# A change to a kernel

A Trainium2 kernel in raw Bass. Each change is traced through the code before it is run; then its result is given, and at the end why.

## The kernel

This version passes the check below. Parts that the changes do not touch are left out, as marked.

~~~python
from contextlib import ExitStack
import numpy as np
import concourse.bass as bass
from concourse import mybir
F32 = mybir.dt.float32
F32R = mybir.dt.float32r
ALU = mybir.AluOpType
ACT = mybir.ActivationFunctionType
AX = mybir.AxisListType
B, C, SIDE = 8, 128, 32
N = SIDE * SIDE
P = 128
HALF = 512
TILES = N // P
# ... lines 15 to 17 left out
TAPS = 7
NK = TAPS * TAPS
KEPS = 1e-8
NZ = 7
CH = 16 * NZ
NF = (NK + 1) // 2
UA = 2 * CH + 2 * NF
UB = 4 * NZ
UR = UA + TILES * UB
UO = CH
def ana_cols(t):
    def pair(k):
        return 2 * UA + UB * (2 * k + 1)
    own = min(t, TILES - 1 - t)
# ... lines 32 to 37 left out
UW = sum(2 * UA + UB * (2 * k + 1) for k in range(TILES // 2))
# ... lines 39 to 41 left out
T_END = T_COS + N
K_MID, K_LO, K_ROWS = 32, 64, 96
# ... lines 44 to 50 left out
ML_P2, ML_P = 0, 1
ML_ABS, ML_BIG = 3, 5
ML_TINY, ML_RB = 6, 7
ML_S, ML_A = 8, 10
ML_SQ, ML_N2, ML_NR = 12, 14, 15
ML_M, ML_D = 16, 17
# ... lines 57 to 59 left out
ML_UV = 25
ML_LAM, ML_L2 = 27, 28
ML_E, ML_K, ML_RS = 29, 30, 31
# ... lines 63 to 68 stand in the diff
    def rounded(v):
        bits = v.view(np.uint32)
# ... lines 71 to 74 left out
def shape_tables():
# ... lines 76 to 86 left out
        for row in range(SIDE):
# ... lines 88 to 93 left out
    centre = taps[:NF]
    for t in range(TILES):
        start, _, at = ana_cols(t)
        over = start + UO - at
        own = start + UA + UB * t if t < TILES // 2 else start
        for hl in range(4):
            hh = 4 * t + hl
            for w in range(SIDE):
                row = hl * SIDE + w
# ... lines 103 to 107 left out
    syn = np.zeros((P, T_END))
# ... lines 109 to 128 left out
    gam = np.zeros((K_ROWS, GAM + NK * NK))
# ... lines 130 to 134 left out
    for row in range(CH):
# ... lines 136 to 151 left out
    syn = np.concatenate([syn_hi[:, near], syn_lo[:, near], syn_hi[:, far], syn_lo[:, far]], 1)
# ... lines 153 to 155 left out
def attention_filter_kernel(nc, x, norm_w, norm_b, wq, bq, wk, bk, wv, bv, wp, bp, w1, b1, w2, b2,
# ... lines 157 to 159 left out
    with ExitStack() as ctx:
        def sb(name, shape, dt=F32):
            return ctx.enter_context(nc.sbuf_tensor(name, shape, dt))
# ... lines 163 to 166 left out
        def over(*groups):
            held = []
            for names in groups[:-1]:
                with ExitStack() as phase:
# ... lines 171 to 189 stand in the diff
             ("RTH", [P, 4 * P], F32R), ("RTL", [P, 4 * P], F32R),
             ("VTH", [P, 4 * P], F32R), ("VTL", [P, 4 * P], F32R),
# ... lines 192 to 215 left out
        MINUS_HALF, ONE = sb("MINUS_HALF", [P, 1]), sb("ONE", [P, 1])
        PLUS_HALF = sb("PLUS_HALF", [P, 1])
        UNUSED = sb("UNUSED", [P, 1])
        NMX, RS, RI = sb("NMX", [P, 2]), sb("RS", [P, 4]), sb("RI", [P, 4])
        W1, B1, W2 = sb("W1", [NK, HID]), sb("B1", [HID, 1]), sb("W2", [HID, 3])
        B2 = sb("B2", [NK, 3])
        C25, W1S, HIDV = sb("C25", [NF, B]), sb("W1S", [NF, HID]), sb("HIDV", [HID, B])
        ML = sb("ML", [NK, ML_END, B])
# ... lines 224 to 229 left out
        QI, KI, VI, RI_ = 0, 1, 2, 3
        def s_bank(t):
# ... lines 232 to 251 stand in the diff
        s = {n: sem(n) for n in names}
        block = ctx.enter_context(nc.Block())
# ... lines 254 to 271 left out
        def _(sp):
            sp.dma_start(MISC[:], misc).then_inc(s["d_misc"], 16)
            for i, w in ((0, wq), (1, wk), (4, wr)):
                sp.dma_start(WRAW[:, i, :], w).then_inc(s["d_w"], 16)
            sp.wait_ge(s["d_vec"], 16 * 6)
            sp.dma_start(W1[:], w1).then_inc(s["d_mlp"], 16)
            sp.dma_start(B1[:], b1.rearrange("(c a) -> c a", a=1)).then_inc(s["d_mlp"], 16)
            sp.dma_start(W2[:], w2).then_inc(s["d_mlp"], 16)
            sp.dma_start(B2[:], b2.rearrange("(a c) -> a c", a=1).broadcast_to([NK, 3]))\
                .then_inc(s["d_mlp"], 16)
# ... lines 282 to 291 stand in the diff
                    .then_inc(s["d_out"], 16)
            for h in range(2):
                half = slice(h * HALF, (h + 1) * HALF)
                sp.wait_ge(s["v_o"], 2 * (B - 1) + h + 1)
                sp.dma_start(out_v[:, B - 1, half], X[:, (B - 1) * N + h * HALF:][:, 0:HALF])\
                    .then_inc(s["d_out"], 16)
            sp.wait_ge(s["d_out"], 16 * (B + 1))
        @block.tensor
        def _(pe):
            def mm(o, a, b_, start, stop):
                return pe.matmul(o, a, b_, start=start, stop=stop)
            pe.wait_ge(s["d_misc"], 16)
# ... lines 304 to 383 left out
            def out_project(p, h, nxt):
# ... lines 385 to 403 left out
            def features(t, o):
                start, width, at = ana_cols(t)
                cols = slice(start, start + width)
                for n, (a, r) in enumerate(passes(XTH[:, t, :], XTL[:, t, :],
                                                  ANH[:, cols], ANL[:, cols])):
                    ins = pe.matmul(o[:, at:at + width], a, r, start=t == FIRST and n == 0,
                                    stop=t == LAST and n == 2, skip_group_check=True)
                return ins
            def analysis(p):
                pe.wait_ge(s["v_xl"], 2 * p + 2)
                pe.wait_ge(s["d_ana"], 32)
# ... lines 415 to 417 left out
            def rt(n):
                pe.wait_ge(s["g_rst"], 2 * n + 2)
                if n > 0:
                    pe.wait_ge(s["v_rtl"], n)
                else:
                    pe.wait_ge(s["v_lo"], 2 * TILES * B)
                for i, c in enumerate((1, 2, 3, 0)):
                    ins = pe.transpose(bank(4)[0:CH, i * P:(i + 1) * P],
                                       RST[:, c * CH:(c + 1) * CH], eye)
                ins.then_inc(s["p_rt"], 1)
            def r3(n):
# ... lines 429 to 435 stand in the diff
                    d_ = slice((2 + c) * P, (3 + c) * P)
                    for a, r in passes(SPH[0:CH, w], SPL[0:CH, w], RTH[0:CH, d_], RTL[0:CH, d_]):
                        ins = mm(bank(5)[:, 0:P], a, r, m == 0, m == 5)
                        m += 1
                ins.then_inc(s["p_r3"], 1)
            def v3(n):
# ... lines 442 to 450 stand in the diff
                    if i >= 2:
                        if i == 2:
                            pe.wait_ge(s["v_v3l"], n + 1)
                        w = slice(2 * P + (i - 2) * CH, 2 * P + (i - 1) * CH)
# ... lines 455 to 461 stand in the diff
                    pe.wait_ge(s["a_kbh"], n + 1)
                if n > 0:
                    pe.wait_ge(s["a_kh2"], 2 * n + h - 1)
                else:
                    pe.wait_ge(s["a_exp"], TILES * B)
                mm(bank(2 + h), KB[0:K_ROWS, :], COS[0:K_ROWS, h * HALF:(h + 1) * HALF],
                   True, True).then_inc(s["p_kh"], 1)
            def z(b, h):
                pe.wait_ge(s["v_vtl"], b + 1)
                pe.wait_ge(s["d_far"], 16)
                if b == 0 and h == 1:
                    pe.wait_ge(s["a_ur"], B + 1)
# ... lines 474 to 488 left out
            def mix(b, h, last=False):
                if last:
# ... lines 491 to 502 stand in the diff
                b0, b1 = BATCHES[g]
                for b in range(b0, b1):
                    ins = mm(o[0:NF, C25_AT + b - b0:C25_AT + b - b0 + 1],
                             R[:, b * UR + UO + 2 * CH + NF:b * UR + UO + UA],
                             MISC[:, M_MEAN:M_MEAN + 1], True, True)
                ins.then_inc(s["p_c25"], 1)
            def hidden(g, o):
                b0, b1 = BATCHES[g]
                pe.wait_ge(s["v_c25"], g + 1)
                mm(o[0:HID, HID_AT:HID_AT + b1 - b0], W1S[:], C25[:, b0:b1], True, True)\
                    .then_inc(s["p_hid"], 1)
            def parameters(g, o):
                b0, b1 = BATCHES[g]
                pe.wait_ge(s["v_hid"], g + 1)
                for j in range(3):
                    at = PAR_AT + j * (b1 - b0)
                    ins = mm(o[0:NK, at:at + b1 - b0], W2[:, j:j + 1].broadcast_to([HID, NK]),
                             HIDV[:, b0:b1], True, True)
                ins.then_inc(s["p_par"], 1)
            def kernel_sum(g, o):
                b0, b1 = BATCHES[g]
                pe.wait_ge(s["a_ex"], g + 1)
                mm(o[0:NK, SUM_AT:SUM_AT + b1 - b0], MISC[0:NK, M_ONES:M_ONES + NK],
                   ML[:, ML_K, b0:b1], True, True).then_inc(s["p_sum"], 1)
            def kernel_thirds(g, o):
                b0, b1 = BATCHES[g]
                pe.wait_ge(s["v_k"], g + 1)
                for n, w in enumerate((M_SEL, M_SELT)):
                    at = K3_AT + n * (b1 - b0)
                    ins = mm(o[0:K_ROWS, at:at + b1 - b0], MISC[0:NK, w:w + K_ROWS],
                             K[:, b0:b1], True, True)
                ins.then_inc(s["p_k3"], 1)
# ... lines 535 to 557 stand in the diff
                    pe.wait_ge(s["v_wl"], 1)
                    project(0, QI, "p_q", 0)
                    project(0, KI, "p_k", N)
                for t in range(TILES):
                    if prev and t == 0:
                        values(p, 0, 2)
                    if t >= 2:
                        pe.wait_ge(s["a_exp"], TILES * b + t - 1)
# ... lines 566 to 570 left out
                    if prev:
                        if t == 1:
# ... lines 573 to 576 left out
                            if not nxt:
                                parameters(0, bank(MISC_BANK))
# ... lines 579 to 585 stand in the diff
                            x1_transposes(p, 0)
                        if t == 4:
                            values(p, 1, 2)
                    else:
                        if t == 3:
                            pe.wait_ge(s["d_mlp"], 16 * 4)
# ... lines 592 to 594 left out
                    if t == 4:
                        if prev:
                            pe.wait_ge(s["v_xl"], 2 * p + 1)
# ... lines 598 to 615 left out
                if nxt:
                    pe.wait_ge(s["a_exp"], TILES * b + TILES - 1)
                    project(b + 1, QI, "p_q", 0)
                    pe.wait_ge(s["a_exp"], TILES * b + TILES)
                    project(b + 1, KI, "p_k", N)
                else:
                    pe.wait_ge(s["a_exp"], TILES * b + TILES - 1)
# ... lines 623 to 625 left out
                if not nxt:
# ... lines 627 to 700 stand in the diff
            act.dma_start(X[:, 0:N], x_v[0]).then_inc(s["d_x0"], 16)
            for i, w in ((3, wp), (2, wv)):
                act.dma_start(WRAW[:, i, :], w).then_inc(s["d_w2"], 16)
            for i, v in enumerate((norm_w, norm_b, bq, bk, bv, bp)):
                act.dma_start(VEC[:, i:i + 1], v.rearrange("(c a) -> c a", a=1))\
                    .then_inc(s["d_vec"], 16)
            act.wait_ge(s["g_one"], 2)
            act.wait_ge(s["g_zero"], 1)
            act.activation(UNUSED[:], ONE[:], ACT.Exp).then_inc(s["a_ur"], 1)
# ... lines 710 to 724 left out
            def out_hi(p, h, pv=PV_BANK):
                act.wait_ge(s["p_pv"], 2 * p + h + 1)
                act.activation(HNH[:, h * HALF:(h + 1) * HALF], bank(pv), ACT.Identity,
                               scale=GAO[:, 0:1]).then_inc(s["a_oh"], 1)
# ... lines 729 to 751 left out
            def misc_hi(dst, done, n, out_sem):
                act.wait_ge(s[done], n)
                act.activation(dst, bank(MISC_BANK).rearrange("p (j n) -> p j n", j=4), ACT.Copy)\
                    .then_inc(s[out_sem], 1)
# ... lines 756 to 761 left out
            def g_hi(n):
                act.wait_ge(s["v_gf"], n + 1)
                if n > 0:
                    act.wait_ge(s["p_vt"], n)
                act.activation(GH[0:CH, :], GF[0:CH, :], ACT.Copy).then_inc(s["a_gh"], 1)
            def g3_copy(n):
# ... lines 768 to 775 left out
            def khat_copy(n, h):
                act.wait_ge(s["p_kh"], 2 * n + h + 1)
                if n > 0:
                    act.wait_ge(s["g_kx"], 2 * n + h - 1)
                act.activation(KHAT[:, h * HALF:(h + 1) * HALF], bank(2 + h), ACT.Copy)\
                    .then_inc(s["a_kh2"], 1)
# ... lines 782 to 784 left out
            def z_hi(b, h):
                d_ = slice(h * HALF, (h + 1) * HALF)
                copy(ZH[:, d_], ZF[:, d_], "v_z", 2 * b + h + 1, "a_zh")
            def rt_hi(n):
                copy(RTH[0:CH, :], bank(4, HALF, CH), "p_rt", n + 1, "a_rth")
# ... lines 790 to 793 left out
            def vt_hi(n):
                copy(VTH[0:CH, :], bank(6, HALF, CH), "p_vt", n + 1, "a_vth")
            def magnitudes(g):
                b0, b1 = BATCHES[g]
# ... lines 798 to 808 stand in the diff
                b0, b1 = BATCHES[g]
                act.wait_ge(s["v_ex"], g + 1)
                act.activation(ML[:, ML_K, b0:b1], ML[:, ML_E, b0:b1], ACT.Exp, scale=-1.0)\
                    .then_inc(s["a_ex"], 1)
            def k3_hi(g, o):
                b0, b1 = BATCHES[g]
                act.wait_ge(s["p_k3"], g + 1)
                act.activation(K3[:].rearrange("p (g b) -> p g b", g=2)[:, :, b0:b1],
                               o[0:K_ROWS, K3_AT:K3_AT + 2 * (b1 - b0)]
                               .rearrange("p (g b) -> p g b", g=2), ACT.Copy)\
                    .then_inc(s["a_k3"], 1)
            def features_copy(p, bank_):
                act.wait_ge(s["p_u"], p + 1)
                act.activation(R[:, bass.ds(p * UR, UR)], bank(bank_, UR), ACT.Copy)\
                    .then_inc(s["a_ur"], 1)
# ... lines 824 to 863 left out
            def tail(p):
                et_hi(p, 7)
                out_hi(p, 0)
                k_hi(0)
# ... lines 868 to 919 stand in the diff
            TT, TS, STT = dve.tensor_tensor, dve.tensor_scalar, dve.scalar_tensor_tensor
# ... lines 921 to 959 left out
            mb = bank(MISC_BANK)
# ... lines 961 to 1002 left out
            def et_lo(b, t):
# ... lines 1004 to 1006 left out
                for k in range(2):
                    dve.wait_ge(s["a_hi"], 2 * (TILES * b + t) + k + 1)
                    part = (slice(None), h, slice(4 * k, 4 * k + 4), slice(i * P, (i + 1) * P))
                    TT(etl[part], bank(ET_BANK + k).rearrange("p (j n) -> p j n", j=4),
                       eth[part].bitcast(F32), ALU.subtract).then_inc(s["v_lo"], 1)
            def misc_lo(lo, hi, done, n, out_sem):
                dve.wait_ge(s[done], n)
                TT(lo, bank(MISC_BANK).rearrange("p (j n) -> p j n", j=4), hi.bitcast(F32),
                   ALU.subtract).then_inc(s[out_sem], 1)
# ... lines 1016 to 1021 left out
            def residual(p, h):
                dve.wait_ge(s["p_op"], 2 * p + h + 1)
                dve.wait_ge(s["v_bv"], p + 1)
                dve.wait_ge(s["g_x1"], 2 * p + 1)
                STT(out=T[:, h * HALF:(h + 1) * HALF], in0=bank(MISC_BANK),
                    scalar=BV[:, bass.ds(p, 1)], in1=X[:, bass.ds(p * N + h * HALF, HALF)],
                    op0=ALU.add, op1=ALU.add).then_inc(s["v_x1"], 1)
# ... lines 1029 to 1031 left out
            def g_full(n):
# ... lines 1033 to 1040 left out
            def g_lo(n):
                dve.wait_ge(s["v_gf"], n + 1)
                lo(GL[0:CH, :], GF[0:CH, :], GH[0:CH, :], "a_gh", n + 1, "v_gl")
            def rt_lo(n):
                lo(RTL[0:CH, :], bank(4, HALF, CH), RTH[0:CH, :], "a_rth", n + 1, "v_rtl")
# ... lines 1046 to 1049 left out
            def z_sum(b, h):
                d_ = slice(h * HALF, (h + 1) * HALF)
                dve.wait_ge(s["p_z"], 2 * b + h + 1)
                dve.wait_ge(s["g_kx"], 2 * b + h + 1)
                if b > 0:
                    dve.wait_ge(s["g_zl"], 2 * b + h - 1)
                TT(ZF[:, d_], bank(h), KX[:, d_], ALU.add).then_inc(s["v_z"], 1)
            def z_lo_last(h):
                d_ = slice(h * HALF, (h + 1) * HALF)
                lo(ZL[:, d_], ZF[:, d_], ZH[:, d_], "a_zh", 2 * (B - 1) + h + 1, "v_zl")
# ... lines 1060 to 1066 stand in the diff
                dve.wait_ge(s["a_ur"], b1 + 1)
                TT(fr, fr, fr, ALU.mult).then_inc(s["v_m2"], 1)
                dve.wait_ge(s["v_m2"], 2 * g + 1)
                TT(fr[:, :, 0:NF], fr[:, :, 0:NF], fr[:, :, NF:2 * NF], ALU.add)\
                    .then_inc(s["v_m2"], 1)
            def centre_copy(g, o):
                b0, b1 = BATCHES[g]
                dve.wait_ge(s["p_c25"], g + 1)
                dve.tensor_copy(C25[:, b0:b1], o[0:NF, C25_AT:C25_AT + b1 - b0])\
                    .then_inc(s["v_c25"], 1)
            def hidden_relu(g, o):
                b0, b1 = BATCHES[g]
                dve.wait_ge(s["p_hid"], g + 1)
                TS(HIDV[:, b0:b1], o[0:HID, HID_AT:HID_AT + b1 - b0], B1[:, 0:1], 0.0,
                   ALU.add, ALU.max).then_inc(s["v_hid"], 1)
            ml = [0]
            def small(ins):
                ml[0] += 1
                ins.then_inc(s["v_ml"], 1)
            def settle():
                dve.wait_ge(s["v_ml"], ml[0])
            def params(g, o):
                b0, b1 = BATCHES[g]
# ... lines 1090 to 1104 stand in the diff
                if part == 1:
                    small(STT(out=m(ML_ABS, 2), in0=m(ML_P, 2), scalar=-1.0, in1=m(ML_P, 2),
# ... lines 1107 to 1113 left out
                    small(dve.reciprocal(m(ML_RB), m(ML_RB)))
                    settle()
# ... lines 1116 to 1135 stand in the diff
                    settle()
                    small(TT(m(ML_SC, 2), m(ML_GE, 2), wide(ML_D, 2), ALU.mult))
# ... lines 1138 to 1142 left out
                    small(TT(m(ML_SC), m(ML_SC), m(ML_SGN), ALU.mult))
                    settle()
# ... lines 1145 to 1151 stand in the diff
                    small(STT(out=m(ML_UV + 1), in0=m(ML_SC), scalar=y_, in1=m(ML_UV + 1),
                              op0=ALU.mult, op1=ALU.add))
# ... lines 1154 to 1159 left out
                elif part == 5:
                    small(dve.reciprocal(m(ML_LAM, 2), m(ML_LAM, 2)))
                    small(TT(m(ML_UV, 2), m(ML_UV, 2), wide(ML_RN, 2), ALU.mult))
# ... lines 1163 to 1172 stand in the diff
                small(dve.reciprocal(rs, rs))
                settle()
                TT(K[:, b0:b1], ML[:, ML_K, b0:b1], rs, ALU.mult).then_inc(s["v_k"], 1)
            def k3_lo(g, o):
                b0, b1 = BATCHES[g]
                k3 = K3[K_LO:K_ROWS, :].rearrange("p (g b) -> p g b", g=2)[:, :, b0:b1]
                lo(k3, o[K_LO:K_ROWS, K3_AT:K3_AT + 2 * (b1 - b0)]
                   .rearrange("p (g b) -> p g b", g=2), k3, "a_k3", g + 1, "v_k3")
            def g_columns(g, o):
                b0, b1 = BATCHES[g]
                nb = b1 - b0
                dve.wait_ge(s["p_g1"], g + 1)
                for k in range(2):
                    dve.tensor_copy(GC.rearrange("p (b c) -> p c b", b=B)
                                    [:, k * 2 * NZ:(k + 1) * 2 * NZ, b0:b1],
                                    o[0:CH, G_AT:G_AT + 4 * NZ * nb]
                                    .rearrange("p (c b) -> p c b", b=2 * nb)
                                    [:, :, k * nb:(k + 1) * nb]).then_inc(s["v_g1"], 1)
            def g3_columns(g, o):
                b0, b1 = BATCHES[g]
                nb = b1 - b0
                at = G_AT + 4 * NZ * nb
                dve.wait_ge(s["p_g3"], g + 1)
                dve.tensor_copy(G3C[0:NK, :].rearrange("p (b c) -> p c b", b=B)[:, :, b0:b1],
                                o[0:NK, at:at + NK * nb].rearrange("p (c b) -> p c b", b=nb))\
                    .then_inc(s["v_g3"], 1)
            def image(b, cur, prev, nxt):
                p = b - 1
                mb = bank(MISC_BANK)
                if not nxt:
                    magnitudes_squared(0)
                if not prev:
# ... lines 1205 to 1223 stand in the diff
                        misc_lo(XTL[:, 0:4, :], XTH[:, 0:4, :], "a_xh", 2 * p + 1, "v_xl")
                    if t == 6:
# ... lines 1226 to 1233 left out
                    if not nxt and t == 1:
                        hidden_relu(0, mb)
                    if prev and t == 1:
# ... lines 1237 to 1242 stand in the diff
                    if nxt and t == 5:
                        group_norm_b(b + 1, MISC_BANK)
# ... lines 1245 to 1275 left out
            def tail(p):
                u = bank(LAST_U_BANK)
# ... lines 1278 to 1305 stand in the diff
                if i == 1:
                    hidden_relu(1, o)
                if i == 3:
                    kernel_norm(1, o)
# ... lines 1310 to 1326 stand in the diff
                    kernel_chain(1, 4)
                if i == 3:
                    k3_lo(1, o)
                if more:
                    vt_lo(i + 1)
                if i == 1:
# ... lines 1333 to 1343 stand in the diff
            pool.memset(MINUS_HALF[:], -0.5).then_inc(s["g_one"], 1)
            pool.memset(ONE[:], 1.0).then_inc(s["g_one"], 1)
            pool.memset(PLUS_HALF[:], 0.5).then_inc(s["g_one"], 1)
            pool.memset(UNUSED[:], 0.0).then_inc(s["g_zero"], 1)
            pool.memset(GAO[:], 1.0).then_inc(s["g_x1"], 1)
            pool.wait_ge(s["g_one"], 1)
            def rstd(n):
                pool.wait_ge(s["v_gn"], 6 * n + 3)
                TT(GD[:], GS[:], MINUS_HALF[:], ALU.pow).then_inc(s["g_gn"], 1)
# ... lines 1353 to 1368 left out
            def keep_x1(p, h):
                pool.wait_ge(s["v_x1"], 2 * p + h + 1)
                pool.tensor_copy(X[:, bass.ds(p * N + h * HALF, HALF)],
                                 T[:, h * HALF:(h + 1) * HALF]).then_inc(s["g_x1"], 1)
# ... lines 1373 to 1388 left out
            def angle_root(g):
                b0, b1 = BATCHES[g]
                pool.wait_ge(s["g_one"], 3)
                pool.wait_ge(s["v_n2"], g + 1)
                TT(ML[:, ML_NR, b0:b1], ML[:, ML_N2, b0:b1],
                   PLUS_HALF[0:NK, :].broadcast_to([NK, b1 - b0]), ALU.pow)\
                    .then_inc(s["g_nr"], 1)
# ... lines 1396 to 1400 left out
            def image(b, cur, prev, nxt):
                p = b - 1
                for t in range(TILES):
# ... lines 1404 to 1411 left out
                    if nxt and t == 5:
                        rstd(b + 1)
# ... lines 1414 to 1446 stand in the diff
                if more > 2:
# ... lines 1448 to 1469 left out
~~~

## The check

Each version is built for the chip and then run in the instruction-level simulator with its race detector on. The run must end, and the outputs must be finite and agree with the reference within bounds. A version can fail by a data race, a semaphore race, a deadlock, NaN or inf, wrong values, a read of memory that it has not written, or a refusal by the build. The simulator fills memory that was never written with NaN and refuses most reads of bytes that still belong to an earlier tile.

## Change 1, to the kernel above

~~~diff
--- before.py
+++ after.py
@@ -63,6 +63,7 @@
 ML_END = 32
 GAM = 2 * NZ * CH
 BATCHES = ((0, B - 2), (B - 2, B))
+SMALL = 35
 S_U = 2 * (2 * P + 2 * CH)
 S_END = S_U + 4 * HALF
 def parts(a):
@@ -171,19 +172,22 @@
                     held += [phase.enter_context(nc.sbuf_tensor(*n)) for n in names]
             return held + [sb(*n) for n in groups[-1]]
         XTF, COS = over([("XTF", [P, N], F32)], [("COS", [P, N], F32R)])
+        ANHF, ANLF, ANH, ANL = over([("ANHF", [P, UW], F32), ("ANLF", [P, UW], F32)],
+                                    [("ANH", [P, UW], F32R), ("ANL", [P, UW], F32R)])
         HNH, HNL = sb("HNH", [P, N], F32R), sb("HNL", [P, N], F32R)
         VH, VL = sb("VH", [P, TILES, P], F32R), sb("VL", [P, TILES, P], F32R)
         XTH, XTL = sb("XTH", [P, TILES, P], F32R), sb("XTL", [P, TILES, P], F32R)
         R = sb("R", [P, B * UR])
-        ANH, ANL = sb("ANH", [P, UW], F32R), sb("ANL", [P, UW], F32R)
         MISC = sb("MISC", [P, M_END])
-        (E, QH, QL, KH, KL, ETH, ETL,
+        (E, QH, QL, KH, KL, ETH, ETL, SYF, _, GAMF,
          SY, RST, GC, R3S, G3S, _, GAMT, _,
          RTH, RTL, VTH, VTL, GH, GL, V3, KB, GF, G3C, _,
          ZH, ZL, ZF, _, KHAT, KX, _) = over(
             [("E", [P, 4 * N], F32), ("QH", [P, N], F32R), ("QL", [P, N], F32R),
              ("KH", [P, N], F32R), ("KL", [P, N], F32R),
              ("ETH", [P, 2 * TILES * HALF], F32R), ("ETL", [P, 2 * TILES * HALF], F32R)],
+            [("SYF", [P, S_END], F32), ("GAP", [P, 4 * N - S_END], F32),
+             ("GAMF", [P, GAM + NK * NK], F32)],
             [("SY", [P, S_END], F32R), ("RST", [P, 4 * P], F32), ("GC", [P, B * 4 * NZ], F32),
              ("R3S", [P, P], F32), ("G3S", [P, P], F32), ("GAP0", [P, 96], F32),
              ("GAMT", [P, GAM + NK * NK + 7], F32R), ("GAP1", [P, 120], F32),
@@ -232,20 +236,21 @@
             return PS[:, (t % 2) * N:(t % 2 + 1) * N]
         def bank(i, n=HALF, parts=P):
             return PS[0:parts, i * HALF:i * HALF + n]
-        ET_BANK, PV_BANK, MISC_BANK = 4, 6, 7
+        ET_BANK, PV_BANK, MISC_BANK, NET_BANK = 4, 6, 7, 7
         C25_AT, HID_AT, PAR_AT, SUM_AT, K3_AT, G_AT = 0, 16, 32, 64, 96, 0
         GN1_AT, GN2_AT, GN3_AT, W1S_AT = 256, 288, 304, 320
         LAST_PV_BANK, LAST_U_BANK = 0, 1
-        MIX_BANK = (5, 7)
+        def mix_bank(b, h):
+            return bank(7 if b == B - 1 and h == 1 else 5)
         names = """
-            d_x0 d_xs d_xt d_w d_w2 d_vec d_misc d_ana d_cos d_near d_far d_mlp d_gam d_out
+            d_x0 d_xs d_xt d_w d_w2 d_vec d_misc d_ana d_cos d_near d_far d_mlp d_gam d_gam3 d_out
             g_one g_zero p_wt v_wpt v_wt p_bvp v_bvp v_bqs a_wh v_wl p_w1s v_w1s a_root
             v_st p_gn1 p_gn2 v_gn g_gn v_t a_hh v_hl g_hl
             p_q a_qh v_ql p_k a_kh v_kl p_vf a_vh g_vl
             a_oh v_ol p_op p_bv v_bv v_gao
             p_s v_mx a_exp v_ri g_scl p_tr a_hi v_lo
             p_pv v_x1 g_x1 p_xt a_xh v_xl p_u a_ur
-            v_m2 a_mag p_c25 v_c25 p_hid v_hid p_par v_par v_ml v_n2 g_nr a_lam v_ex a_ex p_sum v_k
+            v_m2 a_mag p_c25 v_c25 p_hid v_hid p_par v_ml v_n2 g_nr a_nr a_lam v_ex a_ex p_sum v_k
             p_k3 a_k3 v_k3 g_g3z p_g1 p_g3 v_g1 v_g3
             g_rst p_rt a_rth v_rtl p_r3 a_r3 a_g3s p_v3 a_v3h v_v3l v_gf a_gh v_gl p_vt a_vth v_vtl
             a_kbh p_kh a_kh2 g_kx p_z v_z a_zh g_zl v_zl p_o v_o""".split()
@@ -282,10 +287,21 @@
             sp.dma_start(XTF[:], xt[0]).then_inc(s["d_xt"], 16)
             for b in range(1, B):
                 sp.dma_start(X[:, b * N:(b + 1) * N], x_v[b]).then_inc(s["d_xs"], 16)
+            sp.dma_start(ANHF[:], anah).then_inc(s["d_ana"], 16)
+            sp.dma_start(ANLF[:], anal).then_inc(s["d_ana"], 16)
             with sp.Fori(1, B) as b:
                 sp.wait_ge(s["g_hl"], 2 * b)
                 sp.dma_start(XTF[:], xt[bass.ds(b, 1), :, :].rearrange("a p n -> (a p) n"))\
                     .then_inc(s["d_xt"], 16)
+            sp.wait_ge(s["g_vl"], 2 * B)
+            sp.dma_start(XTF[:], cos).then_inc(s["d_cos"], 16)
+            sp.wait_ge(s["p_s"], TILES * B)
+            sp.dma_start(GAMF[0:K_ROWS, 0:GAM], gam[:, 0:GAM]).then_inc(s["d_gam"], 16)
+            sp.dma_start(GAMF[0:K_ROWS, GAM:GAM + NK * NK], gam[:, GAM:GAM + NK * NK])\
+                .then_inc(s["d_gam3"], 16)
+            sp.wait_ge(s["p_tr"], 2 * TILES * B)
+            sp.dma_start(SYF[:, 0:S_U], syn[:, 0:S_U]).then_inc(s["d_near"], 16)
+            sp.dma_start(SYF[:, S_U:S_END], syn[:, S_U:S_END]).then_inc(s["d_far"], 16)
             with sp.Fori(0, B - 1) as b:
                 sp.wait_ge(s["v_o"], 2 * b + 2)
                 sp.dma_start(out_v[:, bass.ds(b, 1), :], X[:, bass.ds(b * N, N)])\
@@ -429,7 +445,7 @@
                 pe.wait_ge(s["v_rtl"], n + 1)
                 pe.wait_ge(s["d_near"], 16)
                 if n > 1:
-                    pe.wait_ge(s["v_o"], 2 * n - 3)
+                    pe.wait_ge(s["v_o"], 2 * n - 2)
                 m = 0
                 for c in range(2):
                     w = slice(c * P, (c + 1) * P)
@@ -442,9 +458,10 @@
                 pe.wait_ge(s["a_r3"], n + 1)
                 pe.wait_ge(s["a_g3s"], n + 1)
                 mm(bank(5)[:, P:2 * P], G3S, R3S, True, True).then_inc(s["p_v3"], 1)
-            def vt(n):
-                pe.wait_ge(s["v_gl"], n + 1)
-                for i in range(4):
+            def vt(n, half):
+                if half == 0:
+                    pe.wait_ge(s["v_gl"], n + 1)
+                for i in (2 * half, 2 * half + 1):
                     d_ = slice(i * P, (i + 1) * P)
                     g = slice(i * CH, (i + 1) * CH)
                     jobs = list(passes(GH[0:CH, g], GL[0:CH, g], RTH[0:CH, d_], RTL[0:CH, d_]))
@@ -455,7 +472,8 @@
                         jobs += [(SPH[:, w], V3[:]), (SPL[0:NK, w], V3[0:NK, :])]
                     for m, (a, r) in enumerate(jobs):
                         ins = mm(bank(6)[0:CH, d_], a, r, m == 0, m == len(jobs) - 1)
-                ins.then_inc(s["p_vt"], 1)
+                if half == 1:
+                    ins.then_inc(s["p_vt"], 1)
             def khat(n, h):
                 if h == 0:
                     pe.wait_ge(s["d_cos"], 16)
@@ -491,12 +509,12 @@
                     pe.wait_ge(s["v_zl"], h + 1)
                 else:
                     pe.wait_ge(s["g_zl"], 2 * b + h + 1)
-                if b > 0:
-                    pe.wait_ge(s["v_o"], 2 * b + h - 1)
+                if h == 1 and not last:
+                    pe.wait_ge(s["v_o"], 2 * b + 1)
                 d_ = slice(h * HALF, (h + 1) * HALF)
                 for m, (a, r) in enumerate(passes(WH[:, RI_, :], WL[:, RI_, :],
                                                   ZH[:, d_], ZL[:, d_])):
-                    ins = mm(bank(MIX_BANK[h]), a, r, m == 0, m == 2)
+                    ins = mm(mix_bank(b, h), a, r, m == 0, m == 2)
                 ins.then_inc(s["p_o"], 1)
             def centre(g, o):
                 pe.wait_ge(s["a_mag"], g + 1)
@@ -535,23 +553,27 @@
             def k3_of(g, n):
                 b0, b1 = BATCHES[g]
                 return K3[:].rearrange("p (g b) -> p g b", g=2)[:, 0:n, b0:b1]
-            def border_one(g, o):
+            def border_one(g, o, part):
                 n = 2 * (BATCHES[g][1] - BATCHES[g][0])
-                pe.wait_ge(s["v_k3"], g + 1)
-                pe.wait_ge(s["d_gam"], 16)
-                for i in range(2 * NZ):
+                if part == 0:
+                    pe.wait_ge(s["v_k3"], g + 1)
+                    pe.wait_ge(s["d_gam"], 16)
+                for i in range(NZ * part, NZ * (part + 1)):
                     ins = mm(o[0:CH, G_AT + i * n:G_AT + (i + 1) * n],
                              GAMR[:, i * CH:(i + 1) * CH], k3_of(g, 2), True, True)
-                ins.then_inc(s["p_g1"], 1)
-            def border_two(g, o):
+                if part == 1:
+                    ins.then_inc(s["p_g1"], 1)
+            def border_two(g, o, part):
                 n = BATCHES[g][1] - BATCHES[g][0]
                 at = G_AT + 4 * NZ * n
-                if g == 0:
-                    pe.wait_ge(s["v_g1"], 2)
-                for i in range(NK):
+                if part == 0:
+                    pe.wait_ge(s["v_g1"], 2 * g + 2)
+                    pe.wait_ge(s["d_gam3"], 16)
+                for i in range(NK * part // 4, NK * (part + 1) // 4):
                     ins = mm(o[0:NK, at + i * n:at + (i + 1) * n],
                              GAM3R[:, i * NK:(i + 1) * NK], k3_of(g, 1), True, True)
-                ins.then_inc(s["p_g3"], 1)
+                if part == 3:
+                    ins.then_inc(s["p_g3"], 1)
             def image(b, cur, prev, nxt):
                 p = b - 1
                 if not prev:
@@ -579,7 +601,7 @@
                         if t == 2:
                             values(p, 1, 0)
                             if not nxt:
-                                pe.wait_ge(s["v_par"], 1)
+                                pe.wait_ge(s["v_ml"], 3)
                             out_project(p, 0, nxt)
                         if t == 3:
                             values(p, 1, 1)
@@ -627,74 +649,78 @@
                     kernel_thirds(0, bank(0))
             attention(image, pe)
             def tail(p):
+                g = bank(LAST_U_BANK)
                 values(p, 0, 2)
                 transposes(p, 7)
-                border_one(0, bank(LAST_U_BANK))
+                border_one(0, g, 0)
+                border_one(0, g, 1)
                 values(p, 0, 3)
                 rt(0)
                 values(p, 1, 0, pv=LAST_PV_BANK)
+                border_two(0, g, 0)
                 out_project(p, 0, False)
                 values(p, 1, 1, pv=LAST_PV_BANK)
-                border_two(0, bank(LAST_U_BANK))
+                border_two(0, g, 1)
                 x1_transposes(p, 0)
                 values(p, 1, 2, pv=LAST_PV_BANK)
-                r3(0)
+                border_two(0, g, 2)
                 khat(0, 0)
                 values(p, 1, 3, pv=LAST_PV_BANK)
-                v3(0)
-                khat(0, 1)
+                border_two(0, g, 3)
+                r3(0)
+                out_project(p, 1, False)
                 pe.wait_ge(s["v_g3"], 1)
                 pe.wait_ge(s["v_xl"], 2 * p + 1)
                 for k in TILE_ORDER[:TILES // 2]:
-                    features(k, bank(LAST_U_BANK))
-                out_project(p, 1, False)
-                vt(0)
+                    features(k, g)
                 x1_transposes(p, 1)
-                rt(1)
-                z(0, 0)
+                v3(0)
+                khat(0, 1)
+                vt(0, 0)
+                vt(0, 1)
                 pe.wait_ge(s["v_xl"], 2 * p + 2)
                 for k in TILE_ORDER[TILES // 2:]:
-                    ins = features(k, bank(LAST_U_BANK))
+                    ins = features(k, g)
                 ins.then_inc(s["p_u"], 1)
+                rt(1)
             def step(i, more):
-                small = bank(MIX_BANK[1])
-                if i > 0:
-                    z(i, 0)
+                o = bank(NET_BANK)
+                z(i, 0)
+                if i == 4:
+                    border_one(1, o, 0)
                 if more:
                     r3(i + 1)
+                if i == 1:
+                    hidden(1, o)
+                if i == 3:
+                    kernel_sum(1, o)
                 z(i, 1)
-                if i in (1, 3, 4):
-                    pe.wait_ge(s["v_o"], 2 * i)
                 if i == 1:
-                    hidden(1, small)
-                if i == 3:
-                    kernel_sum(1, small)
+                    parameters(1, o)
                 if i == 4:
-                    border_one(1, small)
-                    border_two(1, small)
+                    border_one(1, o, 1)
                 if more:
                     v3(i + 1)
                     khat(i + 1, 0)
                     khat(i + 1, 1)
                     if i == 0:
-                        centre(1, small)
-                    if i == 1:
-                        parameters(1, small)
+                        centre(1, o)
                     if i == 3:
-                        kernel_thirds(1, small)
-                    vt(i + 1)
+                        kernel_thirds(1, o)
+                    vt(i + 1, 0)
                 mix(i, 0, last=more == 0)
+                if i == 4:
+                    border_two(1, o, 0)
+                if more:
+                    vt(i + 1, 1)
+                if i == 4:
+                    border_two(1, o, 1)
                 if more > 1:
                     rt(i + 2)
-                if i == 0:
-                    pe.wait_ge(s["v_c25"], 2)
-                if i == 1:
-                    pe.wait_ge(s["v_par"], 2)
-                if i == 3:
-                    pe.wait_ge(s["v_k3"], 2)
+                mix(i, 1, last=more == 0)
                 if i == 4:
-                    pe.wait_ge(s["v_g3"], 2)
-                mix(i, 1, last=more == 0)
+                    border_two(1, o, 2)
+                    border_two(1, o, 3)
             synthesis(tail, step)
         @block.scalar
         def _(act):
@@ -798,11 +824,17 @@
                 act.wait_ge(s["v_m2"], 2 * g + 2)
                 act.activation(FR[:, b0:b1, NF:2 * NF], FR[:, b0:b1, 0:NF], ACT.Sqrt)\
                     .then_inc(s["a_mag"], 1)
-                act.wait_ge(s["a_ur"], 1)
-                act.activation(UNUSED[:], ONE[:], ACT.Exp).then_inc(s["a_root"], 1)
+                if g == 0:
+                    act.wait_ge(s["a_ur"], 1)
+                    act.activation(UNUSED[:], ONE[:], ACT.Exp).then_inc(s["a_root"], 1)
+            def angle_root(g):
+                b0, b1 = BATCHES[g]
+                act.wait_ge(s["v_n2"], g + 1)
+                act.activation(ML[:, ML_NR, b0:b1], ML[:, ML_N2, b0:b1], ACT.Sqrt)\
+                    .then_inc(s["a_nr"], 1)
             def lam(g):
                 b0, b1 = BATCHES[g]
-                act.wait_ge(s["v_par"], g + 1)
+                act.wait_ge(s["v_ml"], SMALL * g + 3)
                 act.activation(ML[:, ML_LAM, b0:b1], ML[:, ML_P2, b0:b1], ACT.Exp)\
                     .then_inc(s["a_lam"], 1)
             def kernel_exp(g):
@@ -868,52 +900,54 @@
                 rt_hi(0)
                 g_hi(0)
                 misc_hi(XTH[:, 0:4, :], "p_xt", 2 * p + 1, "a_xh")
+                khat_copy(0, 0)
+                out_hi(p, 1, LAST_PV_BANK)
                 g3_copy(0)
                 r3_copy(0)
-                khat_copy(0, 0)
-                out_hi(p, 1, LAST_PV_BANK)
+                misc_hi(XTH[:, 4:8, :], "p_xt", 2 * p + 2, "a_xh")
                 v3_hi(0)
                 khat_copy(0, 1)
                 k_hi(1)
                 g3_copy(1)
                 vt_hi(0)
-                misc_hi(XTH[:, 4:8, :], "p_xt", 2 * p + 2, "a_xh")
+                features_copy(p, LAST_U_BANK)
+                g_hi(1)
                 rt_hi(1)
-                g_hi(1)
-                z_hi(0, 0)
-                features_copy(p, LAST_U_BANK)
-            small = bank(MIX_BANK[1])
+            o = bank(NET_BANK)
             def step(i, more):
-                if more and i > 0:
+                if more and 0 < i < 5:
                     g_hi(i + 1)
+                if i == 0:
+                    magnitudes(1)
                 if more:
                     r3_copy(i + 1)
-                if i > 0:
-                    z_hi(i, 0)
-                else:
-                    magnitudes(1)
+                z_hi(i, 0)
+                if i == 5:
+                    g3_copy(6)
+                    g_hi(6)
                 if more:
                     v3_hi(i + 1)
                 z_hi(i, 1)
                 if more > 1 and i != 4:
                     g3_copy(i + 2)
+                if i == 6:
+                    g_hi(7)
                 if more:
                     khat_copy(i + 1, 0)
                     khat_copy(i + 1, 1)
                 if i == 3:
-                    k3_hi(1, small)
+                    k3_hi(1, o)
                 if more > 1:
                     k_hi(i + 2)
-                if i == 4:
-                    g3_copy(6)
                 if more:
                     vt_hi(i + 1)
-                if more > 1:
-                    rt_hi(i + 2)
                 if i == 1:
+                    angle_root(1)
                     lam(1)
                 if i == 2:
                     kernel_exp(1)
+                if more > 1:
+                    rt_hi(i + 2)
             synthesis(tail, step)
         @block.vector
         def _(dve):
@@ -1060,7 +1094,7 @@
             def result(b, h):
                 dve.wait_ge(s["p_o"], 2 * b + h + 1)
                 xs = X[:, bass.ds(b * N + h * HALF, HALF)]
-                TT(xs, bank(MIX_BANK[h]), xs, ALU.add).then_inc(s["v_o"], 1)
+                TT(xs, mix_bank(b, h), xs, ALU.add).then_inc(s["v_o"], 1)
             def magnitudes_squared(g):
                 b0, b1 = BATCHES[g]
                 fr = FR[:, b0:b1, :]
@@ -1090,15 +1124,18 @@
                 dve.wait_ge(s["p_par"], g + 1)
                 for j, row in enumerate((ML_P, ML_P + 1, ML_P2)):
                     at = PAR_AT + j * (b1 - b0)
-                    small(TS(ML[:, row, b0:b1], o[0:NK, at:at + b1 - b0], B2[:, j:j + 1],
-                             None, ALU.add))
+                    to = ML[:, row, b0:b1]
+                    small(TS(to, o[0:NK, at:at + b1 - b0], B2[:, j:j + 1], None, ALU.add))
                 settle()
-                TS(ML[:, ML_P2, b0:b1], ML[:, ML_P2, b0:b1], 1.0, None, ALU.mult)\
-                    .then_inc(s["v_par"], 1)
+            def rows(g, i, n):
+                b0, b1 = BATCHES[g]
+                return ML[:, i:i + n, b0:b1]
             def kernel_chain(g, part):
                 b0, b1 = BATCHES[g]
                 def m(i, n=1):
-                    return ML[:, i:i + n, b0:b1]
+                    return rows(g, i, n)
+                def own(i):
+                    return ML[:, i:i + 1, b0:b1]
                 def wide(i, n):
                     return m(i).broadcast_to([NK, n, b1 - b0])
                 x_, y_ = MISC[0:NK, M_XY:M_XY + 1], MISC[0:NK, M_XY + 1:M_XY + 2]
@@ -1116,20 +1153,20 @@
                     small(TT(m(ML_S, 4), m(ML_P, 4), wide(ML_RB, 4), ALU.mult))
                     settle()
                 elif part == 2:
-                    p1 = ML[:, ML_S + 1:ML_S + 4:2, b0:b1]
+                    p1 = m(ML_S + 1, 3)[:, 0:3:2, :]
                     small(TT(p1, p1, wide(ML_TINY, 2), ALU.add))
                     settle()
                     small(TT(m(ML_SQ, 2), m(ML_S, 2), m(ML_S, 2), ALU.mult))
                     settle()
-                    TT(m(ML_N2), m(ML_SQ), m(ML_SQ + 1), ALU.add).then_inc(s["v_n2"], 1)
+                    TT(own(ML_N2), m(ML_SQ), m(ML_SQ + 1), ALU.add).then_inc(s["v_n2"], 1)
                     small(TS(m(ML_GE), m(ML_S + 1), 0.0, None, ALU.is_lt))
                     small(TS(m(ML_GE + 1), m(ML_S + 1), 0.0, None, ALU.is_ge))
                     small(TS(m(ML_SGN), m(ML_S), 0.0, None, ALU.is_ge))
                     settle()
                     small(TS(m(ML_SGN), m(ML_SGN), 2.0, -1.0, ALU.mult, ALU.add))
                 elif part == 3:
-                    dve.wait_ge(s["g_nr"], g + 1)
-                    small(TT(m(ML_M), m(ML_A + 1), m(ML_NR), ALU.add))
+                    dve.wait_ge(s["a_nr" if g else "g_nr"], 1)
+                    small(TT(m(ML_M), m(ML_A + 1), own(ML_NR), ALU.add))
                     settle()
                     small(TT(m(ML_D), m(ML_M), m(ML_A), ALU.subtract))
                     small(TT(m(ML_NN), m(ML_M), m(ML_M), ALU.mult))
@@ -1145,7 +1182,7 @@
                 elif part == 4:
                     small(TS(m(ML_UV, 2), m(ML_SC, 2), x_, None, ALU.mult))
                     dve.wait_ge(s["a_lam"], g + 1)
-                    small(TS(m(ML_L2), m(ML_LAM), KEPS, None, ALU.add))
+                    small(TS(m(ML_L2), own(ML_LAM), KEPS, None, ALU.add))
                     settle()
                     small(STT(out=m(ML_UV), in0=m(ML_SC + 1), scalar=y_, in1=m(ML_UV),
                               op0=ALU.mult, op1=ALU.subtract))
@@ -1163,10 +1200,10 @@
                     settle()
                     small(TT(m(ML_UV, 2), m(ML_UV, 2), m(ML_LAM, 2), ALU.mult))
                     settle()
-                    TT(m(ML_E), m(ML_UV), m(ML_UV + 1), ALU.add).then_inc(s["v_ex"], 1)
+                    TT(own(ML_E), m(ML_UV), m(ML_UV + 1), ALU.add).then_inc(s["v_ex"], 1)
             def kernel_norm(g, o):
                 b0, b1 = BATCHES[g]
-                rs = ML[:, ML_RS, b0:b1]
+                rs = rows(g, ML_RS, 1)[:, 0, :]
                 dve.wait_ge(s["p_sum"], g + 1)
                 small(TS(rs, o[0:NK, SUM_AT:SUM_AT + b1 - b0], KEPS, None, ALU.add))
                 settle()
@@ -1205,19 +1242,6 @@
                     project_lo(QL, QH, 0, BQS[:, 0:1], "a_qh", "v_ql", b)
                     project_lo(KL, KH, N, VEC[:, 3:4], "a_kh", "v_kl", b)
                 for t in range(TILES):
-                    if not nxt:
-                        if t == 2:
-                            params(0, mb)
-                        if t == 3:
-                            kernel_chain(0, 1)
-                        if t == 4:
-                            kernel_chain(0, 2)
-                        if t == 5:
-                            kernel_chain(0, 3)
-                        if t == 6:
-                            kernel_chain(0, 4)
-                        if t == 7:
-                            kernel_chain(0, 5)
                     if prev and t == 3:
                         residual(p, 0)
                     if prev and t == 4:
@@ -1237,6 +1261,18 @@
                         et_lo(p, 7)
                     if t >= 2:
                         et_lo(b, t - 2)
+                    if not nxt:
+                        if t == 2:
+                            params(0, mb)
+                            kernel_chain(0, 1)
+                        if t == 3:
+                            kernel_chain(0, 2)
+                        if t == 5:
+                            kernel_chain(0, 3)
+                        if t == 6:
+                            kernel_chain(0, 4)
+                        if t == 7:
+                            kernel_chain(0, 5)
                     if nxt and t == 2:
                         dve.wait_ge(s["d_xs"], 16 * (B - 1))
                         stats(b + 1)
@@ -1278,28 +1314,30 @@
                 et_lo(p, 7)
                 g_columns(0, u)
                 out_lo(p, 0)
+                rt_lo(0)
                 g_full(0)
-                rt_lo(0)
                 residual(p, 0)
                 g_lo(0)
-                g3_columns(0, u)
                 misc_lo(XTL[:, 0:4, :], XTH[:, 0:4, :], "a_xh", 2 * p + 1, "v_xl")
                 g_full(1)
                 out_lo(p, 1, LAST_PV_BANK)
+                g3_columns(0, u)
+                residual(p, 1)
+                misc_lo(XTL[:, 4:8, :], XTH[:, 4:8, :], "a_xh", 2 * p + 2, "v_xl")
                 v3_lo(0)
-                residual(p, 1)
                 vt_lo(0)
-                misc_lo(XTL[:, 4:8, :], XTH[:, 4:8, :], "a_xh", 2 * p + 2, "v_xl")
+                magnitudes_squared(1)
+                g_lo(1)
                 rt_lo(1)
-                g_lo(1)
-                z_sum(0, 0)
-                magnitudes_squared(1)
-            o = bank(MIX_BANK[1])
+            o = bank(NET_BANK)
             def step(i, more):
-                if i > 0:
-                    z_sum(i, 0)
-                    if more:
-                        g_lo(i + 1)
+                z_sum(i, 0)
+                if i == 5:
+                    g_columns(1, o)
+                    g_full(6)
+                    g3_columns(1, o)
+                if more and i > 0:
+                    g_lo(i + 1)
                 if i == 2:
                     kernel_chain(1, 3)
                 z_sum(i, 1)
@@ -1310,17 +1348,15 @@
                 if not more:
                     z_lo_last(0)
                     z_lo_last(1)
-                if i == 4:
-                    g3_columns(1, o)
-                    g_columns(1, o)
                 if more:
                     v3_lo(i + 1)
                 if i == 1:
                     params(1, o)
-                if more > 1:
+                if more > 1 and i != 4:
                     g_full(i + 2)
                 if i == 0:
                     centre_copy(1, o)
+                result(i, 0)
                 if i == 1:
                     kernel_chain(1, 1)
                 if i == 2:
@@ -1333,11 +1369,11 @@
                     kernel_chain(1, 2)
                 if i == 2:
                     kernel_chain(1, 5)
-                result(i, 0)
                 if more > 1:
                     rt_lo(i + 2)
                 result(i, 1)
             synthesis(tail, step)
+            assert ml[0] == 2 * SMALL
         @block.gpsimd
         def _(pool):
             TT = pool.tensor_tensor
@@ -1414,33 +1450,21 @@
                     scale(b, t)
                     if prev and t == 3:
                         keep_x1(p, 0)
-                    if not prev and t == 7:
-                        pool.dma_start(ANH[:], anah).then_inc(s["d_ana"], 16)
-                        pool.dma_start(ANL[:], anal).then_inc(s["d_ana"], 16)
-                    if not nxt and t == 4:
+                    if not nxt and t == 3:
                         angle_root(0)
-                    if not nxt and t == 6:
-                        pool.wait_ge(s["g_vl"], 2 * B)
-                        pool.dma_start(COS[:], cos).then_inc(s["d_cos"], 16)
             attention(image, pool)
             def tail(p):
-                pool.wait_ge(s["p_s"], TILES * B)
-                pool.dma_start(GAMT[0:K_ROWS, 0:GAM + NK * NK], gam).then_inc(s["d_gam"], 16)
                 rst(0)
-                pool.dma_start(SY[:, 0:S_U], syn[:, 0:S_U]).then_inc(s["d_near"], 16)
-                pool.dma_start(SY[:, S_U:S_END], syn[:, S_U:S_END]).then_inc(s["d_far"], 16)
                 pool.memset(G3S, 0.0).then_inc(s["g_g3z"], 1)
                 keep_x1(p, 0)
                 rst(1)
                 k_x1(0, 0)
+                keep_x1(p, 1)
                 k_x1(0, 1)
-                keep_x1(p, 1)
                 rst(2)
             def step(i, more):
                 if more:
                     z_lo(i, 0)
-                    if i == 2:
-                        angle_root(1)
                     z_lo(i, 1)
                     k_x1(i + 1, 0)
                     k_x1(i + 1, 1)
~~~

### Trace

1. Hunks in order.
- Constants: `SMALL = 35`.
- Buffers: `ANHF/ANLF` over `ANH/ANL`; `SYF`, `GAP`, `GAMF` over the E/Q/K region.
- Banks and semaphores: `NET_BANK` 7; `mix_bank(b, h)` is bank 5 except bank 7 for the last image's h=1. `v_par` goes; `a_nr` and `d_gam3` come.
- SP now issues the ana, cos, gam and syn loads.
- PE: `r3` waits `v_o` 2n-2; `vt` is split in halves; `mix` has new waits; `border_one/two` are in parts; tail and step are reordered.
- ACT: `angle_root`, and a new order. DVE: `mix_bank`, `g_columns(1)` in step 5. Pool: its loads removed.

2. Do the overlays line up? GAM = 2·7·112 = 1568, and with 2401 that is 3969 columns. S_U = 2·(256+224) = 960 and S_END = 3008. `GAMF` starts at 3008 + (4096-3008) = 4096. `GAMT` starts at 3008+512+224+128+128+96 = 4096. The starts agree, and the fp32 and F32R names cover the same bytes.

3. Are the SP loads held back from the old owners? The gam load goes over Q and K after `p_s` reaches TILES*B, so the last score matmuls have completed. The syn load goes over E after `p_tr` reaches 2*TILES*B, so the last transposes have read E. The cos load waits for `g_vl` 2*B, the wait that Pool used before. Each new load has its own semaphore except the two ana loads. Those are waited for at 32, the full sum, so an early part count cannot pass it. A same-dtype fp32 copy is legal on SP.

4. Does `lam` read a finished ML_P2? `params(1)` issues three `small` ops after 35 of group 0, and `lam(1)` waits for 35+3. That depends on the count of 35. Some chain lines are left out, but the added assert `ml[0] == 2 * SMALL` fixes the total, and both groups run the same code. This holds.

5. Bank 5 across images. `r3(i+1)` waits `v_o` >= 2(i+1)-2 = 2i. At i=1 that is 2, so both results of image 0 have been read. At i=6 it is 12. `mix(i,1)` waits `v_o` 2i+1, so `result(i,0)` is done. For i=7, h=1 goes to bank 7 and needs no such wait. These reuses are ordered.

6. Bank 5 within one step. Who protects V3 from `mix(i,0)`? `v3(i+1)` writes `bank(5)[:, P:2P]`, and its consumers are `v3_hi(i+1)` on ACT and then `v3_lo(i+1)` on DVE. Formerly the whole `vt(i+1)` stood before `mix(i,0)`, and its i==2 pass waited `pe.wait_ge(s["v_v3l"], n + 1)`. Now `vt(i+1, 0)` covers only i = 0 and 1, so it never reaches that wait. The wait sits in `vt(i+1, 1)`, which is issued after `mix(i, 0)`.

7. Could another wait stand in for it? At step 0, PE runs `v3(1)`, `khat(1,0)`, `khat(1,1)`, `centre(1)`, `vt(1,0)`, `mix(0,0)`. The waits after `v3(1)`, beside `d_cos` 16, which `khat(0, 0)` had already passed, are:
- `a_kbh` 2: `k_hi(1)`, in ACT's tail.
- `a_kh2` 1 and 2: the copies for image 0, in the tail.
- `a_mag` 2: `magnitudes(1)`, ahead of `v3_hi(1)` on ACT.
- `v_gl` 2: `g_lo(1)`, in DVE's tail.
- `g_zl` 1: Pool's `z_lo(0,0)`, which rests on `z_hi(0,0)` and `z_sum(0,0)`. Both stand before `v3_hi(1)` and `v3_lo(1)`.

None requires `a_v3h` or `v_v3l` for n=1. The waits of `z` come before `v3(1)` and cannot order its readers.

8. A middle trip, i=2. The waits, beside `d_cos` 16, are `a_kbh` 4, `v_gl` 4, `g_zl` 5 and `a_kh2` up to 6. `g_lo(3)` is again before `v3_lo(3)` on DVE, and `z_hi(2,0)` is before `v3_hi(3)` on ACT. `mix(2,0)` then writes all 512 columns of bank 5, columns 128 to 255 included. The V3 read is unordered against it. The PSUM page of the Trainium skill says that a TensorE write and a ScalarE or VectorE read of one bank and quadrant at once collide, and nothing arbitrates. At i=7 there is no next V3, so the last trip is clean.

9. The border work of group 1. `border_two(1, o, 0)` in PE step 4 waits `v_g1` >= 2·1+2 = 4. The tail's `g_columns(0)` gives 2, and the other 2 come from `g_columns(1, o)`. DVE runs that at `i == 5`, after `z_sum(5, 0)`, which needs `p_z` 11. PE issues `z(5, 0)` only in step 5, behind the blocked `border_two`. PE waits for DVE and DVE for PE: a hang in step 4 on any schedule that gets there.

10. Remaining places. `angle_root(1)` on ACT waits `v_n2` 2, and DVE part 3 of g=1 waits `a_nr` 1, the only increment of that semaphore. Group 0 keeps `g_nr` 1. `own` and `rows` address the same ML bytes. `keep_x1(p,1)` before `k_x1(0,1)` needs `v_x1` 2p+2, which follows `out_project(p,1)`, now placed earlier on PE. No new fault there.

11. Ranking. Two faults stand. The missing order between `v3_hi(1)`/`v3_lo(1)` and `mix(0,0)` on bank 5 arises already in step 0. Its absence is a property of the semaphore graph, so a detector that follows ordering sees it whatever the timing. The circular wait on `v_g1` is equally certain, but lies four steps later. The forecast is therefore a data race on PSUM bank 5, with the hang as the outcome if the detector does not object to the earlier accesses.

Verdict before the run: it fails with a data race (chance of passing: 3 in 100).

### Result

The version read memory that it had not written, or went out of bounds.

~~~text
RuntimeError: Attempt to read data for sbuf tensor ANH (id: 12) accessed memory that's potentially conflicting with
  - ANHF (line 172, 
~~~

## Trying a fix

The message, cut after "line 172", says that a read of ANH met bytes still recorded as ANHF's. `over` places ANHF and ANH on the same columns; SP's `sp.dma_start(ANHF[:], anah)` writes under the first name and `features` reads under the second, which nothing wrote. XTF/COS, SYF/SY and GAMF/GAMT repeat the slip. A repair must write each tensor under its own name, without a cast on SP: a float32 view of the destination does both and keeps the loads on SP. Steps 6 to 9 found the V3 race and the `v_g1` hang; both are mended here. Step 6 of the kernel hangs too: DVE's `g_lo(7)` waits for `g_hi(7)`, which ACT issues after `z_hi(6, 1)`, which needs the `z_sum(6, 1)` behind `g_lo(7)`.

~~~diff
--- before.py
+++ after.py
@@ -173,6 +173,5 @@
             return held + [sb(*n) for n in groups[-1]]
         XTF, COS = over([("XTF", [P, N], F32)], [("COS", [P, N], F32R)])
-        ANHF, ANLF, ANH, ANL = over([("ANHF", [P, UW], F32), ("ANLF", [P, UW], F32)],
-                                    [("ANH", [P, UW], F32R), ("ANL", [P, UW], F32R)])
+        ANH, ANL = sb("ANH", [P, UW], F32R), sb("ANL", [P, UW], F32R)
         HNH, HNL = sb("HNH", [P, N], F32R), sb("HNL", [P, N], F32R)
         VH, VL = sb("VH", [P, TILES, P], F32R), sb("VL", [P, TILES, P], F32R)
@@ -180,5 +179,5 @@
         R = sb("R", [P, B * UR])
         MISC = sb("MISC", [P, M_END])
-        (E, QH, QL, KH, KL, ETH, ETL, SYF, _, GAMF,
+        (E, QH, QL, KH, KL, ETH, ETL,
          SY, RST, GC, R3S, G3S, _, GAMT, _,
          RTH, RTL, VTH, VTL, GH, GL, V3, KB, GF, G3C, _,
@@ -187,6 +186,4 @@
              ("KH", [P, N], F32R), ("KL", [P, N], F32R),
              ("ETH", [P, 2 * TILES * HALF], F32R), ("ETL", [P, 2 * TILES * HALF], F32R)],
-            [("SYF", [P, S_END], F32), ("GAP", [P, 4 * N - S_END], F32),
-             ("GAMF", [P, GAM + NK * NK], F32)],
             [("SY", [P, S_END], F32R), ("RST", [P, 4 * P], F32), ("GC", [P, B * 4 * NZ], F32),
              ("R3S", [P, P], F32), ("G3S", [P, P], F32), ("GAP0", [P, 96], F32),
@@ -288,6 +285,6 @@
             for b in range(1, B):
                 sp.dma_start(X[:, b * N:(b + 1) * N], x_v[b]).then_inc(s["d_xs"], 16)
-            sp.dma_start(ANHF[:], anah).then_inc(s["d_ana"], 16)
-            sp.dma_start(ANLF[:], anal).then_inc(s["d_ana"], 16)
+            sp.dma_start(ANH[:].bitcast(F32), anah).then_inc(s["d_ana"], 16)
+            sp.dma_start(ANL[:].bitcast(F32), anal).then_inc(s["d_ana"], 16)
             with sp.Fori(1, B) as b:
                 sp.wait_ge(s["g_hl"], 2 * b)
@@ -295,12 +292,15 @@
                     .then_inc(s["d_xt"], 16)
             sp.wait_ge(s["g_vl"], 2 * B)
-            sp.dma_start(XTF[:], cos).then_inc(s["d_cos"], 16)
+            sp.dma_start(COS[:].bitcast(F32), cos).then_inc(s["d_cos"], 16)
             sp.wait_ge(s["p_s"], TILES * B)
-            sp.dma_start(GAMF[0:K_ROWS, 0:GAM], gam[:, 0:GAM]).then_inc(s["d_gam"], 16)
-            sp.dma_start(GAMF[0:K_ROWS, GAM:GAM + NK * NK], gam[:, GAM:GAM + NK * NK])\
+            sp.dma_start(GAMT[0:K_ROWS, 0:GAM].bitcast(F32), gam[:, 0:GAM])\
+                .then_inc(s["d_gam"], 16)
+            sp.dma_start(GAMT[0:K_ROWS, GAM:GAM + NK * NK].bitcast(F32),
+                         gam[:, GAM:GAM + NK * NK])\
                 .then_inc(s["d_gam3"], 16)
             sp.wait_ge(s["p_tr"], 2 * TILES * B)
-            sp.dma_start(SYF[:, 0:S_U], syn[:, 0:S_U]).then_inc(s["d_near"], 16)
-            sp.dma_start(SYF[:, S_U:S_END], syn[:, S_U:S_END]).then_inc(s["d_far"], 16)
+            sp.dma_start(SY[:, 0:S_U].bitcast(F32), syn[:, 0:S_U]).then_inc(s["d_near"], 16)
+            sp.dma_start(SY[:, S_U:S_END].bitcast(F32), syn[:, S_U:S_END])\
+                .then_inc(s["d_far"], 16)
             with sp.Fori(0, B - 1) as b:
                 sp.wait_ge(s["v_o"], 2 * b + 2)
@@ -510,4 +510,6 @@
                 else:
                     pe.wait_ge(s["g_zl"], 2 * b + h + 1)
+                if h == 0 and not last:
+                    pe.wait_ge(s["v_v3l"], b + 2)
                 if h == 1 and not last:
                     pe.wait_ge(s["v_o"], 2 * b + 1)
@@ -568,5 +570,6 @@
                 at = G_AT + 4 * NZ * n
                 if part == 0:
-                    pe.wait_ge(s["v_g1"], 2 * g + 2)
+                    if g == 0:
+                        pe.wait_ge(s["v_g1"], 2)
                     pe.wait_ge(s["d_gam3"], 16)
                 for i in range(NK * part // 4, NK * (part + 1) // 4):
@@ -916,5 +919,5 @@
             o = bank(NET_BANK)
             def step(i, more):
-                if more and 0 < i < 5:
+                if more and i not in (0, 5):
                     g_hi(i + 1)
                 if i == 0:
@@ -931,6 +934,4 @@
                 if more > 1 and i != 4:
                     g3_copy(i + 2)
-                if i == 6:
-                    g_hi(7)
                 if more:
                     khat_copy(i + 1, 0)
~~~

Writer and reader now share one tensor name, so the ownership conflict ends; byte positions and waits stay. The added `v_v3l` wait orders both V3 readers before the mix, and `v3_lo` needs nothing that PE issues later. Group 1's border writes all precede `z(5, 0)`, so its column copies stay ordered. The main risk is that the build refuses F32R operands written through a float32 view; left-out waits in `g_full` and `g3_copy`, and the count 35, add more. Chance of passing: 50 in 100.

The patched version was refused by the build.

~~~text
DOES NOT COMPILE: [INTERNAL_ERROR] [NCC_INLA001] Unhandled exception with message: === BIR verification failed ===
Reason: Instruction output is consumed by FP32r matmult I-679 but is not rounded to FP32r
Instruction: I-69
Opcode: DMACopy
Instruction Source: (DMACopy: I-69)Source Kernel "kernel:"File "kernel.py",line 287
Output index: 0
Argument AP:
Access Pattern: [[2640,128],[1,2640]]
Offset: 0
Memory Location: {ANH}@SB<0,57472>(128x10560)#Internal DebugInfo: <ANH||[128, 2640]>
~~~

### A second try, on top of the first

The run shows that the overlay fault is gone from this message but the first patch fell short: the build refuses output 0 of DMACopy I-69, memory location ANH, because FP32r matmult I-679 consumes it and it "is not rounded to FP32r". `ANH[:].bitcast(F32)` made both sides of the copy float32, so nothing rounds, whatever the host prepared. COS, GAMT and SY are written the same way. The destination has to stay float32r, and by the DMA page of the Trainium skill that always casts, which only a DMA issued from GpSimd may do. SP cannot supply it, so moving these loads to SP is itself the fault. They return to Pool at the places and waits of the passing kernel; the split `d_gam`/`d_gam3` load stays, and so does the rest of the change.

~~~diff
--- before.py
+++ after.py
@@ -285,22 +285,8 @@
             for b in range(1, B):
                 sp.dma_start(X[:, b * N:(b + 1) * N], x_v[b]).then_inc(s["d_xs"], 16)
-            sp.dma_start(ANH[:].bitcast(F32), anah).then_inc(s["d_ana"], 16)
-            sp.dma_start(ANL[:].bitcast(F32), anal).then_inc(s["d_ana"], 16)
             with sp.Fori(1, B) as b:
                 sp.wait_ge(s["g_hl"], 2 * b)
                 sp.dma_start(XTF[:], xt[bass.ds(b, 1), :, :].rearrange("a p n -> (a p) n"))\
                     .then_inc(s["d_xt"], 16)
-            sp.wait_ge(s["g_vl"], 2 * B)
-            sp.dma_start(COS[:].bitcast(F32), cos).then_inc(s["d_cos"], 16)
-            sp.wait_ge(s["p_s"], TILES * B)
-            sp.dma_start(GAMT[0:K_ROWS, 0:GAM].bitcast(F32), gam[:, 0:GAM])\
-                .then_inc(s["d_gam"], 16)
-            sp.dma_start(GAMT[0:K_ROWS, GAM:GAM + NK * NK].bitcast(F32),
-                         gam[:, GAM:GAM + NK * NK])\
-                .then_inc(s["d_gam3"], 16)
-            sp.wait_ge(s["p_tr"], 2 * TILES * B)
-            sp.dma_start(SY[:, 0:S_U].bitcast(F32), syn[:, 0:S_U]).then_inc(s["d_near"], 16)
-            sp.dma_start(SY[:, S_U:S_END].bitcast(F32), syn[:, S_U:S_END])\
-                .then_inc(s["d_far"], 16)
             with sp.Fori(0, B - 1) as b:
                 sp.wait_ge(s["v_o"], 2 * b + 2)
@@ -1452,9 +1438,21 @@
                     if prev and t == 3:
                         keep_x1(p, 0)
+                    if not prev and t == 7:
+                        pool.dma_start(ANH[:], anah).then_inc(s["d_ana"], 16)
+                        pool.dma_start(ANL[:], anal).then_inc(s["d_ana"], 16)
                     if not nxt and t == 3:
                         angle_root(0)
+                    if not nxt and t == 6:
+                        pool.wait_ge(s["g_vl"], 2 * B)
+                        pool.dma_start(COS[:], cos).then_inc(s["d_cos"], 16)
             attention(image, pool)
             def tail(p):
+                pool.wait_ge(s["p_s"], TILES * B)
+                pool.dma_start(GAMT[0:K_ROWS, 0:GAM], gam[:, 0:GAM]).then_inc(s["d_gam"], 16)
+                pool.dma_start(GAMT[0:K_ROWS, GAM:GAM + NK * NK], gam[:, GAM:GAM + NK * NK])\
+                    .then_inc(s["d_gam3"], 16)
                 rst(0)
+                pool.dma_start(SY[:, 0:S_U], syn[:, 0:S_U]).then_inc(s["d_near"], 16)
+                pool.dma_start(SY[:, S_U:S_END], syn[:, S_U:S_END]).then_inc(s["d_far"], 16)
                 pool.memset(G3S, 0.0).then_inc(s["g_g3z"], 1)
                 keep_x1(p, 0)
~~~

Every table read by an F32R matmul is again written by a casting DMA under its own name, the form that passed the build before the change, so this refusal should end. The waits in front of the loads are those of the passing kernel. The remaining risk is what no run has reached yet: the reordered tail and steps, with left-out waits in `g_full`, `g3_copy` and `rst`. Chance of passing: 62 in 100.

The patched version passed the check.

The last run confirms that the tables, written by Pool under the names that are read, satisfy both the ownership rule and the build. It was not run on a chip. Together the two patches cure the fault, and they give up SP's issue of these loads and the overlap of `mix(i, 0)` with the V3 readers. The second try goes too far where it says that moving these loads to SP is itself the fault. The reported fault is the name, and what SP cannot do is the cast: it could still fill a float32 tensor from which a compute engine writes the float32r table. That was not tried. The `v_v3l`, `v_g1` and `g_hi` hunks passed together with it; no run tested them alone.

## Why change 1 failed

The deciding rule is given with the check: the simulator "refuses most reads of bytes that still belong to an earlier tile". A semaphore wait orders the bytes but does not change their owner. Before the change `pool.dma_start(ANH[:], anah)` and its companions wrote each table under the name that was read, and cast it to float32r on the way.

The first try's run showed a second rule, the build's: for these loads, what an FP32r matmult consumes must be rounded to FP32r by the DMA that writes it. A float32 view of the destination keeps the name and loses the rounding.

On a chip the names vanish: equal width and start, a full-count wait and loaded bytes mean this read would find its data. For the reported fault only the checker objects. Whether the plain copy and the cast give equal bits depends on the host rounding, and was not run.

The trace in hindsight. The sums of step 2 are right, but they do not carry what was rested on them. It found that "the fp32 and F32R names cover the same bytes", and step 3 then checked the old owners, the semaphore counts and the dtype of the copy. The writer's name was never compared with the reader's, though the rule stands in the check. Nor was it asked what an F32R matmul demands of the instruction that writes its operand.

Step 11 ranked first a race in the synthesis steps, though image analysis reads `ANH` earlier.

The bank 5 race of steps 6 to 8 is sound on the printed waits, but no run reached it unpatched. The patched version closes it with a wait for `v_v3l` before `mix(i, 0)`. The `v_g1` hang of step 9 was not reached either; the patched version waits only for `g == 0`.

Step 10 closed too widely with "No new fault there": the hang between `g_lo(7)` and `g_hi(7)` at i=6, which the first try found, was missed. It was not run, and the patched version removes it by issuing `g_hi(7)` at the start of that step.

To carry over. When a load is moved to a second tensor laid over the same bytes, check that every read uses the name that was written. Equal addresses and a completed semaphore do not satisfy this simulator's ownership check. Check also that the new writer still rounds to the dtype that the matmul reads.
